# A change to a kernel

A Trainium2 kernel in Tile for eight cores. Each change is traced through the code before it is run; then its result is given, and at the end why.

## The inputs

From the reference program:

~~~python
kernel_name = 'mk_xattn_seq_d2_seqx_r4_074207'
~~~

The reference program's inputs, by name, type and shape, before any split over the cores:

~~~text
x: bfloat16 [2, 512, 1024]
ctx_4096: bfloat16 [2, 1024, 1024]
fside_BxSxS_0: bfloat16 [2, 512, 512]
L1_xattn_W1: bfloat16 [6, 6]
L1_xattn_g1: bfloat16 [6]
L1_xattn_b1: bfloat16 [6]
L1_xattn_W2: bfloat16 [3, 6]
L1_xattn_g2: bfloat16 [3]
L1_xattn_b2: bfloat16 [3]
L1_xattn_W3: bfloat16 [1, 3]
L1_xattn_g3: bfloat16 [1]
L1_xattn_b3: bfloat16 [1]
~~~

## The kernel

This version passes the check below.

~~~python
import functools
from concourse import bass, mybir
from concourse.libnrt import PhysicalAddress, get_dma_mask_from_physical, logical_to_physical_core_id
dt = mybir.dt
Alu = mybir.AluOpType
Act = mybir.ActivationFunctionType
AX = mybir.AxisListType
F32, BF, U16 = dt.float32, dt.bfloat16, dt.uint16
P = 128
BIG = float(2.0**100)
TINY = 1e-20
EPS = 1e-5
PI = 3.14159265358979
NTOT = 2 * 1024 * 30
def input_shard_spec():
    return {
        "ctx_4096": (("core_a",), None, None),
        "x": (("core_a",), None, ("core_b", "hbm")),
    }
@functools.cache
def _phys(node):
    return [logical_to_physical_core_id(lg, node, trn_type="TRN2") for lg in range(128)]
def _to(arm, sem, src, dst, j, engines=15, skip=0):
    ph = _phys(arm.node_id_4 & 1)
    lg = arm.logical % 128
    me, pd = ph[lg], ph[lg ^ j]
    free = get_dma_mask_from_physical(me, pd) & ~skip
    use = [e for e in range(16) if free >> e & 1]
    first = 2 * (lg % 8) % len(use)
    use = (use[first:] + use[:first])[:engines]
    assert len(use) == engines
    pa = PhysicalAddress.from_phys(pd)
    return bass.RemoteDMATransfer(
        dma_engine_mask=sum(1 << e for e in use),
        srcs=[bass.Src(src)],
        dsts=[bass.Dst(dst, rid=pa.rid, pnc=pa.pnc, write_sem=sem.sem)],
    )
POOL = [mybir.EngineType.Pool]
def to_rank0(tc, cc, sems, pieces, token, marks):
    for arm in tc.SwitchCoreId(POOL, n=256):
        r = arm.logical % 8
        if r == 0:
            continue
        for sem, piece, mark in zip(sems, pieces, marks):
            data = _to(arm, sem, piece[:, 0], piece[:, r], r, 2)
            cc.remote_dma_fused([data, _to(arm, sem, token, mark, 0, 14, data.dma_engine_mask)])
    for sem, piece, mark in zip(sems, pieces, marks):
        cc.wait_inc(sem, 14, acquire=[piece[:, 1:8], mark], expected_ns=3000)
ORD = (0, 2, 1, 3)
class Gather:
    def __init__(self, tc, cc, sems, full):
        self.tc, self.cc, self.sems, self.full = tc, cc, sems, full
    def _across(self, arm, h):
        f = self.full
        self.cc.remote_dma_fused([_to(arm, self.sems[h], f[:, h, 0], f[:, h, 1], 2)])
    def _pair(self, arm, h):
        f = self.full
        src, dst = (f[:, h, i : i + 2].rearrange("p a b -> p (a b)") for i in (0, 2))
        self.cc.remote_dma_fused([_to(arm, self.sems[2 + h], src, dst, 1)])
    def _wait(self, i, acquire):
        self.cc.wait_inc(self.sems[i], 15, acquire=[acquire], expected_ns=2000)
    def first(self):
        for arm in self.tc.SwitchCoreId(POOL, n=256):
            self._across(arm, 0)
        self._wait(0, self.full[:, 0, 1])
    def second(self):
        for arm in self.tc.SwitchCoreId(POOL, n=256):
            self._pair(arm, 0)
            self._across(arm, 1)
        self._wait(2, self.full[:, 0, 2:4].rearrange("p a b -> p (a b)"))
        self._wait(1, self.full[:, 1, 1])
    def third(self):
        for arm in self.tc.SwitchCoreId(POOL, n=256):
            self._pair(arm, 1)
        self._wait(3, self.full[:, 1, 2:4].rearrange("p a b -> p (a b)"))
def merge(*chains):
    cur = [[next(c), i, c] for i, c in enumerate(chains)]
    while cur:
        cur.sort(key=lambda e: e[:2])
        try:
            cur[0][0] = next(cur[0][2])
        except StopIteration:
            cur.pop(0)
def kernel(tc, ins, outs):
    nc = tc.nc
    x, ctx, fs, out = ins["x"], ins["ctx_4096"], ins["fside_BxSxS_0"], outs[0]
    V, S, G, T = nc.vector, nc.scalar, nc.gpsimd, nc.tensor
    with (
        tc.sbuf_pool(name="cst", bufs=1) as cp,
        tc.sbuf_pool(name="big", bufs=1) as bp,
        tc.sbuf_pool(name="big2", bufs=4) as bp2,
        tc.sbuf_pool(name="wrk", bufs=2) as wp,
        tc.psum_pool(name="psS", bufs=2) as ps2,
        tc.psum_pool(name="psq", bufs=2) as psq,
        tc.psum_pool(name="psw", bufs=2) as ps1,
    ):
        _n = [0]
        def ct(shape, d=F32, pool=cp):
            _n[0] += 1
            return pool.tile(shape, d, name=f"t{_n[0]}")
        def w(shape, d=F32):
            return ps1.tile(shape, d, name="w", tag="w")
        def wq(shape, d=F32):
            return psq.tile(shape, d, name="q", tag="q")
        pid = nc.sync.partition_id()
        b0 = pid % 2
        b1 = (pid // 2) % 2
        x_bf = ct([P, 4, 256], BF)
        w0 = ct([P, 4, 512], BF)
        w1 = ct([P, 4, 512], BF)
        prm_b = ct([P, 77], BF)
        cball = bp.tile([P, 4, 8, 256], BF, name="cball", tag="big")
        cb = [cball[:, j] for j in range(4)]
        for s in range(4):
            j0, j1 = ORD[s] & 1, ORD[s] >> 1
            off = 256 * (2 * (j1 + b1 * (1 - 2 * j1)) + j0 + b0 * (1 - 2 * j0))
            nc.sync.dma_start(out=cb[s], in_=ctx[0, :, bass.ds(off, 256)].rearrange("(k p) c -> p k c", p=P))
        nc.sync.dma_start(out=x_bf[:], in_=x[0].rearrange("(t p) c -> p t c", p=P))
        nc.sync.dma_start(out=w0[:], in_=fs[0].rearrange("(t p) c -> p t c", p=P))
        nc.sync.dma_start(out=w1[:], in_=fs[1].rearrange("(t p) c -> p t c", p=P))
        o = 0
        for nm, n in (("W1", 36), ("g1", 6), ("b1", 6), ("W2", 18), ("g2", 3), ("b2", 3), ("W3", 3), ("g3", 1), ("b3", 1)):
            t = ins["L1_xattn_" + nm]
            ap = t[:, :].flatten() if len(t.shape) == 2 else t[:]
            nc.sync.dma_start(out=prm_b[:, o : o + n], in_=ap.unsqueeze(0).broadcast_to([P, n]))
            o += n
        io = ct([P, P])
        G.iota(io[:], [[1, P]], base=0, channel_multiplier=0, allow_small_or_imprecise_dtypes=True)
        iob = ct([P, P], BF)
        G.iota(iob[:], [[1, P]], base=0, channel_multiplier=0, allow_small_or_imprecise_dtypes=True)
        pc = ct([P, 1])
        G.iota(pc[:], [[0, 1]], base=0, channel_multiplier=1, allow_small_or_imprecise_dtypes=True)
        nhalf = ct([P, P])
        G.memset(nhalf[:], -0.5)
        nhalfb = ct([P, P], BF)
        G.memset(nhalfb[:], -0.5)
        ones = ct([P, P])
        G.memset(ones[:], 1.0)
        ident = ct([P, P], BF)
        V.tensor_scalar(ident[:], io[:], pc[:, 0:1], None, op0=Alu.is_equal)
        J = ct([P, 64], BF)
        V.tensor_tensor(J[:], ident[:, 0:64], ident[:, 64:128], op=Alu.add)
        Jm = ct([P, 64], BF)
        V.tensor_copy(Jm[:], J[:])
        V.memset(Jm[:, 60:64], 0.0)
        identf = ct([64, 64])
        V.tensor_scalar(identf[:], io[0:64, 0:64], pc[0:64, 0:1], None, op0=Alu.is_equal)
        sphp = ct([P, 3, 64], BF)
        V.memset(sphp[:], 0.0)
        blk = ct([P, P])
        st3 = ct([P, 2])
        V.memset(st3[:], 0.0)
        hm = ct([P, 2])
        V.tensor_scalar(hm[:, 0:1], pc[:], 64.0, None, op0=Alu.is_lt)
        V.tensor_scalar(hm[:, 1:2], pc[:], 64.0, None, op0=Alu.is_ge)
        Jh = ct([P, 2, 64], BF)
        for h in range(2):
            V.tensor_scalar(Jh[:, h], J[:], hm[:, h : h + 1], None, op0=Alu.mult)
            V.tensor_scalar(blk[:, 64 * h : 64 * h + 64], ones[:, 0:64], hm[:, h : h + 1], 1.0 / NTOT, op0=Alu.mult, op1=Alu.mult)
        attx = ct([P, 2, 32], BF)
        G.memset(attx[:], 0.0)
        lox = ct([P, 4, 32], BF)
        G.memset(lox[:], 0.0)
        hix = ct([P, 4, 32], BF)
        G.memset(hix[:], 0.0)
        R = ct([P, 32, 64], BF)
        G.memset(R[:], 0.0)
        Y = [ct([P, 2, 4, 512], BF) for _ in range(5)]
        sta = [ct([P, 8, k]) for k in (6, 4, 2)]
        gath = ct([P, 4, 8, 256], BF)
        token = ct([P, 16], BF)
        G.memset(token[:], 0.0)
        marks = [ct([P, 16], BF) for _ in range(4)]
        with tc.collective(
            replica_groups=[list(range(8))],
            shared_outs=[t[:] for t in Y + sta + marks + [gath]],
            sems=27,
        ) as cc:
            Sp = [ps2.tile([P, 1024], F32, name="Sp", tag="S") for _ in range(2)]
            cen = ct([P, 2, 3])
            xtab = ct([P, 8, 3], BF)
            rl = ct([P, 4, 256], BF)
            prm = ct([P, 77])
            pW1 = prm[:, 0:36].rearrange("p (o i) -> p o i", o=6)
            pg1, pb1 = prm[:, 36:42], prm[:, 42:48]
            pW2 = prm[:, 48:66].rearrange("p (q o) -> p q o", q=3)
            pg2, pb2, pW3, pg3, pb3 = prm[:, 66:69], prm[:, 69:72], prm[:, 72:75], prm[:, 75:76], prm[:, 76:77]
            v = [[ct([P, 8]) for _ in range(4)] for _ in range(2)]
            idx = [ct([P, 32], U16) for _ in range(2)]
            mask = [ct([P, 1024], BF) for _ in range(2)]
            def warm(n):
                d = w([P, 4, 128])
                for _ in range(n):
                    T.matmul(d[:], iob[:], iob[:].unsqueeze(1).broadcast_to([P, 4, 128]), start=True, stop=True)
            def scores(j):
                for t in range(2):
                    o_ = Sp[t][:, j * 256 : (j + 1) * 256]
                    for k in range(8):
                        T.matmul(o_, cb[0][:, k, t * 128 : (t + 1) * 128], cb[j][:, k, :], start=(k == 0 and j % 2 == 0), stop=False)
            def norms(j, rows, stop=False):
                for t in range(2):
                    for i, s_ in enumerate(rows):
                        lh = nhalf if s_.dtype == F32 else nhalfb
                        T.matmul(Sp[t][:, j * 256 : (j + 1) * 256], lh[:], s_, start=False, stop=stop and i == len(rows) - 1)
            def split(s_):
                hi_, lo_ = ct([P, 256], BF), ct([P, 256], BF)
                S.copy(hi_[:], s_)
                G.tensor_tensor(lo_[:], s_, hi_[:], op=Alu.subtract)
                return [hi_[:], lo_[:]]
            def chain_s():
                yield 10.0
                warm(8)
                yield 13.0
                sq = [bp2.tile([P, 8, 256], F32, name="sq", tag="sq") for _ in range(4)]
                sqa = [ct([P, 256]) for _ in range(4)]
                S.activation(sq[0][:], cb[0], Act.Square)
                scores(0)
                n = 4
                while n:
                    G.tensor_tensor(sq[0][:, 0:n], sq[0][:, 0:n], sq[0][:, n : 2 * n], op=Alu.add)
                    n //= 2
                for j in (1, 2):
                    S.activation(sq[j][:], cb[j], Act.Square)
                    scores(j)
                    V.tensor_reduce(sqa[j][:], sq[j][:].rearrange("p k c -> p c k"), axis=AX.X, op=Alu.add)
                s3 = sq[3]
                scores(3)
                S.activation(s3[:, 0:4], cb[3][:, 0:4], Act.Square)
                s1 = split(sqa[1][:])
                s0 = split(sq[0][:, 0])
                S.activation(s3[:, 4:8], cb[3][:, 4:8], Act.Square)
                V.tensor_reduce(sqa[3][:], s3[:].rearrange("p k c -> p c k"), axis=AX.X, op=Alu.add)
                norms(1, s1)
                norms(0, s0, True)
                s2 = split(sqa[2][:])
                S.activation(rl[:, 0:2], x_bf[:, 0:2], Act.Relu, scale=99.0)
                G.tensor_tensor(rl[:, 0:2], rl[:, 0:2], x_bf[:, 0:2], op=Alu.add)
                S.activation(rl[:, 2:4], x_bf[:, 2:4], Act.Relu, scale=99.0)
                yield 23.0
                norms(2, s2)
                norms(3, [sqa[3][:]], True)
                yield 24.2
                for t in range(2):
                    sa = bp2.tile([P, 2, 1024], F32, name="Sa", tag="sq")
                    Sa.append([sa[:, i] for i in range(2)])
                for t in range(2):
                    V.max(v[t][0][:], Sp[t][:])
                    V.match_replace(Sa[t][0], v[t][0][:], Sp[t][:], -BIG)
                    yield 27.3 + 2.3 * t
                    S.activation(mask[t][:], Sa[t][0], Act.Relu, scale=-1.0 / BIG)
                for t in range(2):
                    V.max_index(idx[t][:, 0:8], v[t][0][:], Sp[t][:])
                yield 31.9
                xtp = w([P, 8, 3])
                for a in range(8):
                    T.matmul(xtp[:, a, :], cb[a // 2][0:3, 0, (a % 2) * 128 : (a % 2) * 128 + 128], ident[0:3, 0:3], start=True, stop=True)
                S.copy(xtab[:], xtp[:])
                S.copy(cen[:], xtp[:, 0:2, :])
            Sa = []
            lo_u = [ct([P, 32], U16) for _ in range(2)]
            hi_u = [ct([P, 32], U16) for _ in range(2)]
            lo = [ct([P, 32], BF) for _ in range(2)]
            hi = [ct([P, 32], BF) for _ in range(2)]
            xyz = ct([P, 3, 2, 30])
            def knock(t, r):
                if 1 <= r < 3:
                    V.match_replace(Sa[t][r % 2], v[t][r][:], Sa[t][(r - 1) % 2], -BIG)
            def passes(t, r):
                s0, n = r * 8, (8 if r < 3 else 6)
                if r:
                    src = Sa[t][(r - 1) % 2]
                    V.max(v[t][r][:], src)
                    V.max_index(idx[t][:, s0 : s0 + 8], v[t][r][:], src)
                knock(t, r)
                sl = slice(s0, s0 + n)
                V.tensor_scalar(lo_u[t][:, sl], idx[t][:, sl], 127, None, op0=Alu.bitwise_and)
                V.tensor_scalar(hi_u[t][:, sl], idx[t][:, sl], 7, None, op0=Alu.logical_shift_right)
                V.tensor_copy(lo[t][:, sl], lo_u[t][:, sl])
                V.tensor_copy(hi[t][:, sl], hi_u[t][:, sl])
            def fetch1(t, r):
                s0, n = r * 8, (8 if r < 3 else 6)
                lbp = ps2.tile([P, 8, P], F32, name="lbp", tag="S")
                for i in range(n):
                    T.matmul(lbp[:, i, :], lo[t][:, s0 + i : s0 + i + 1].broadcast_to([P, P]), ident[:], start=True, stop=True)
                lbs = wp.tile([P, 8, P], BF, name="lbs", bufs=3)
                S.copy(lbs[:, 0:n, :], lbp[:, 0:n, :])
                return lbs
            def fetch2(t, r, lbs):
                s0, n = r * 8, (8 if r < 3 else 6)
                sl = slice(s0, s0 + n)
                oh = wp.tile([P, 8, P], BF, name="oh")
                V.tensor_scalar(oh[:, 0:n, :], lbs[:, 0:n, :], pc[:, 0:1], None, op0=Alu.is_equal)
                vp = w([P, 8, 8, 3])
                for i in range(n):
                    T.matmul(vp[:, i], oh[:, i, :], xtab[:], start=True, stop=True)
                ah = wp.tile([P, 8, 8], F32, name="ah")
                V.tensor_tensor(
                    ah[:, 0:n, :],
                    hi[t][:, sl].unsqueeze(2).broadcast_to([P, n, 8]),
                    io[:, 0:8].unsqueeze(1).broadcast_to([P, n, 8]),
                    op=Alu.is_equal,
                )
                return vp, ah
            def fetch3(t, r, vp, ah):
                s0, n = r * 8, (8 if r < 3 else 6)
                sl = slice(s0, s0 + n)
                va = wp.tile([P, 3, 8, 8], F32, name="va")
                V.tensor_tensor(
                    va[:, :, 0:n, :],
                    vp[:, 0:n].rearrange("p s a c -> p c s a"),
                    ah[:, 0:n, :].unsqueeze(1).broadcast_to([P, 3, n, 8]),
                    op=Alu.mult,
                )
                V.tensor_reduce(xyz[:, :, t, sl], va[:, :, 0:n, :], axis=AX.X, op=Alu.add)
            def neighbours(t0):
                todo = [(t, r) for r in range(4) for t in range(2)]
                n = len(todo)
                st = []
                for i in range(n + 3):
                    if i < n:
                        passes(*todo[i])
                        st.append(fetch1(*todo[i]))
                        t0 += 0.35 if i < 2 else 3.75 if i < 6 else 2.6
                        yield t0
                    if 2 <= i < n + 2:
                        st[i - 2] = fetch2(*todo[i - 2], st[i - 2])
                        t0 += 0.55
                        yield t0
                    if i >= 3:
                        fetch3(*todo[i - 3], *st[i - 3])
                        t0 += 0.55
                        yield t0
            AttT = ct([P, 8, 256], BF)
            K1a = ct([P, 6, 64], BF)
            K1b = ct([64, 6, 64], BF)
            K2 = ct([P, 3, 4, 64], BF)
            K3 = ct([P, 2, 64], BF)
            g1c, b1c = ct([P, 3]), ct([P, 3])
            g2c, b2c = ct([P, 2]), ct([P, 2])
            def chain_k():
                yield 34.0
                G.tensor_copy(prm[:], prm_b[:])
                H = (slice(0, 64), slice(64, 128))
                sb = ct([P, 6])
                A = ct([P, 6, 3])
                G.tensor_tensor(sb[:], pW1[:, :, 3], pW1[:, :, 4], op=Alu.add)
                G.tensor_tensor(sb[:], sb[:], pW1[:, :, 5], op=Alu.add)
                G.tensor_scalar(sb[:], sb[:], 1.0 / 3.0, None, op0=Alu.mult)
                G.tensor_tensor(A[:], pW1[:, :, 0:3], pW1[:, :, 3:6], op=Alu.add)
                G.tensor_tensor(A[:], A[:], sb[:].unsqueeze(2).broadcast_to([P, 6, 3]), op=Alu.subtract)
                G.tensor_scalar(A[:, :, 1:3], A[:, :, 1:3], 2.0, None, op0=Alu.mult)
                Ac = ct([P, 6])
                w2c = ct([P, 3, 4])
                w3c = ct([P, 2])
                for t_ in (w2c, g2c, b2c, w3c):
                    G.memset(t_[:], 0.0)
                for h in range(2):
                    G.tensor_copy(Ac[H[h]], A[H[h], :, h])
                    G.tensor_copy(g1c[H[h]], pg1[H[h]].rearrange("p (t h) -> p h t", h=2)[:, h])
                    G.tensor_copy(b1c[H[h]], pb1[H[h]].rearrange("p (t h) -> p h t", h=2)[:, h])
                    G.tensor_copy(w2c[H[h], :, 0:3], pW2[H[h]].rearrange("p q (t h) -> p h t q", h=2)[:, h])
                    n2 = 2 - h
                    for c_, p_ in ((g2c, pg2), (b2c, pb2), (w3c, pW3)):
                        G.tensor_copy(c_[H[h], 0:n2], p_[H[h], h : h + 2 * n2 - 1 : 2])
                Jp, Jl = Jm[:].unsqueeze(1), Jm[0:64].unsqueeze(1)
                G.tensor_tensor(K1a[:], Jp.broadcast_to([P, 6, 64]), Ac[:].unsqueeze(2).broadcast_to([P, 6, 64]), op=Alu.mult)
                G.tensor_tensor(K1b[:], Jl.broadcast_to([64, 6, 64]), A[0:64, :, 2].unsqueeze(2).broadcast_to([64, 6, 64]), op=Alu.mult)
                w2v = w2c[:].rearrange("p t q -> p (t q)")
                G.tensor_tensor(
                    K2[:].rearrange("p t q s -> p (t q) s"), Jp.broadcast_to([P, 12, 64]), w2v.unsqueeze(2).broadcast_to([P, 12, 64]), op=Alu.mult
                )
                G.tensor_tensor(K3[:], Jp.broadcast_to([P, 2, 64]), w3c[:].unsqueeze(2).broadcast_to([P, 2, 64]), op=Alu.mult)
            hots = []
            TA = 31.3 + 30.0
            done = []
            def chain_a():
                t0 = 31.3
                yield t0
                for t0 in neighbours(t0):
                    yield t0
                done.append(t0)
                pre = ct([P, 1])
                S.activation(pre[:], ones[:, 0:1], Act.Sqrt)
                rel = ct([P, 3, 2, 30])
                V.tensor_tensor(rel[:], xyz[:], cen[:].rearrange("p t c -> p c t").unsqueeze(3).broadcast_to([P, 3, 2, 30]), op=Alu.subtract)
                rf = rel[:].rearrange("p c t s -> p c (t s)")
                X_, Y_, Z_ = rf[:, 0], rf[:, 1], rf[:, 2]
                xab = ct([P, 60])
                S.activation(xab[:], X_, Act.Abs)
                sq3 = ct([P, 3, 60])
                V.tensor_tensor(sq3[:], rf, rf, op=Alu.mult)
                neg = ct([P, 60])
                sgn = ct([P, 60])
                off = ct([P, 60])
                G.tensor_scalar(neg[:], X_, 0.0, None, op0=Alu.is_lt)
                G.tensor_scalar(off[:], Y_, 0.0, PI, op0=Alu.is_ge, op1=Alu.mult)
                G.tensor_scalar(sgn[:], neg[:], -2.0, 1.0, op0=Alu.mult, op1=Alu.add)
                G.tensor_scalar(off[:], off[:], 1.0, -PI / 2, op0=Alu.mult, op1=Alu.add)
                G.tensor_tensor(off[:], off[:], neg[:], op=Alu.mult)
                s2 = ct([P, 60])
                r2 = ct([P, 60])
                RT = ct([P, 3, 60])
                V.tensor_tensor(s2[:], sq3[:, 0], sq3[:, 1], op=Alu.add)
                V.tensor_tensor(r2[:], s2[:], sq3[:, 2], op=Alu.add)
                V.tensor_scalar(RT[:, 0], s2[:], TINY, None, op0=Alu.max)
                V.tensor_scalar(RT[:, 1], r2[:], TINY, None, op0=Alu.max)
                V.scalar_tensor_tensor(RT[:, 2], s2[:], TINY, sq3[:, 2], op0=Alu.max, op1=Alu.add)
                SQ = ct([P, 3, 60])
                S.activation(SQ[:], RT[:], Act.Sqrt)
                S.copy(sphp[:, 0, 0:60], SQ[:, 1])
                yield t0 + 2.2
                den = ct([P, 2, 60])
                V.tensor_tensor(den[:, 0], xab[:], SQ[:, 0], op=Alu.add)
                V.tensor_tensor(den[:, 1], SQ[:, 2], SQ[:, 0], op=Alu.add)
                rat = ct([P, 2, 60])
                rec = ct([P, 2, 60])
                V.reciprocal(rec[:], den[:])
                V.tensor_tensor(rat[:], rec[:], rf[:, 1:3], op=Alu.mult)
                at = ct([P, 2, 60])
                S.activation(at[:], rat[:], Act.Arctan)
                yield t0 + 4.4
                V.scalar_tensor_tensor(sphp[:, 1, 0:60], r2[:], TINY, at[:, 1], op0=Alu.is_ge, op1=Alu.mult)
                ph = ct([P, 60])
                V.tensor_tensor(ph[:], at[:, 0], sgn[:], op=Alu.mult)
                V.tensor_tensor(ph[:], ph[:], off[:], op=Alu.add)
                V.scalar_tensor_tensor(sphp[:, 2, 0:60], s2[:], TINY, ph[:], op0=Alu.is_ge, op1=Alu.mult)
                def all_reduce(st, buf, sem):
                    inc = cc.remote_dma_broadcast_einops(buf[:], st[:], remote_sem=sem, repeat="R p f -> S p R f")
                    cc.wait_inc(sem, inc if isinstance(inc, int) else 16, acquire=[buf[:]], expected_ns=2500)
                def sum_up(buf, k, tp):
                    rs = ct([P, k])
                    V.tensor_reduce(rs[:], buf[:].rearrange("p r k -> p k r"), axis=AX.X, op=Alu.add)
                    T.matmul(tp, blk[:], rs[:], start=True, stop=True)
                def affine(mv, g, b, n):
                    st = ct([P, 2 * n])
                    V.tensor_copy(st[:], mv)
                    m, e2 = st[:, 0:n], st[:, n : 2 * n]
                    mm = ct([P, n])
                    V.tensor_tensor(mm[:], m, m, op=Alu.mult)
                    var = ct([P, n])
                    V.tensor_tensor(var[:], e2, mm[:], op=Alu.subtract)
                    ve = ct([P, n])
                    V.tensor_scalar(ve[:], var[:], 0.0, EPS, op0=Alu.max, op1=Alu.add)
                    rs = ct([P, n])
                    if n == 1:
                        G.tensor_tensor(rs[:], ve[:], nhalf[:, 0:1], op=Alu.pow)
                    else:
                        sd = ct([P, n])
                        S.activation(sd[:], ve[:], Act.Sqrt)
                        V.reciprocal(rs[:], sd[:])
                    sc = ct([P, n])
                    V.tensor_tensor(sc[:], rs[:], g, op=Alu.mult)
                    mc = ct([P, n])
                    V.tensor_tensor(mc[:], m, sc[:], op=Alu.mult)
                    sh = ct([P, n])
                    V.tensor_tensor(sh[:], b, mc[:], op=Alu.subtract)
                    return sc, sh
                MA = ps2.tile([P, 1024], F32, name="MA", tag="S")
                MB = ps2.tile([P, 1024], F32, name="MB", tag="S")
                T.matmul(MA[:, 0:128], sphp[:, 0:2].rearrange("p c s -> p (c s)"), ident[:], start=True, stop=True)
                T.matmul(MA[0:64, 128:256], sphp[:, 2], ident[:], start=True, stop=True)
                spT = ct([P, 2, 128], BF)
                S.copy(spT[:, 0], MA[:, 0:128])
                V.tensor_copy(spT[0:64, 1], MA[0:64, 128:256])
                H1 = MA[:, 512:896].rearrange("p (t n) -> p t n", t=3)
                for ot in range(3):
                    T.matmul(H1[:, ot], K1a[:, 2 * ot : 2 * ot + 2].rearrange("p o s -> p (o s)"), spT[:, 0], start=True, stop=False)
                    T.matmul(H1[:, ot], K1b[:, 2 * ot : 2 * ot + 2].rearrange("p o s -> p (o s)"), spT[0:64, 1], start=False, stop=True)
                yield t0 + 6.6
                junk = ct([P, 3, 128], BF)
                st1 = ct([P, 6])
                V.tensor_reduce(st1[:, 0:3], H1, axis=AX.X, op=Alu.add)
                for ot in range(3):
                    S.activation(junk[:, ot], H1[:, ot], Act.Square, accum_out=st1[:, 3 + ot : 4 + ot])
                all_reduce(st1, sta[0], cc.sems[20])
                yield t0 + 8.6
                sum_up(sta[0], 6, MA[:, 256:262])
                sc1, sh1 = affine(MA[:, 256:262], g1c[:], b1c[:], 3)
                yield t0 + 10.6
                z1 = ct([P, 3, 128])
                u1 = ct([P, 3, 128], BF)
                H2 = MB[:, 0:256].rearrange("p (t n) -> p t n", t=2)
                for ot in range(3):
                    S.activation(z1[:, ot], H1[:, ot], Act.Identity, scale=sc1[:, ot : ot + 1], bias=sh1[:, ot : ot + 1])
                    V.scalar_tensor_tensor(u1[:, ot], z1[:, ot], 0.2, z1[:, ot], op0=Alu.mult, op1=Alu.max)
                for q in range(2):
                    for ot in range(3):
                        T.matmul(H2[:, q], K2[:, ot, 2 * q : 2 * q + 2].rearrange("p q s -> p (q s)"), u1[:, ot], start=(ot == 0), stop=(ot == 2))
                yield t0 + 12.0
                st2 = ct([P, 4])
                V.tensor_reduce(st2[:, 0:2], H2, axis=AX.X, op=Alu.add)
                for q in range(2):
                    S.activation(junk[:, q], H2[:, q], Act.Square, accum_out=st2[:, 2 + q : 3 + q])
                all_reduce(st2, sta[1], cc.sems[21])
                yield t0 + 14.8
                sum_up(sta[1], 4, MB[:, 256:260])
                sc2, sh2 = affine(MB[:, 256:260], g2c[:], b2c[:], 2)
                yield t0 + 16.6
                z2 = ct([P, 2, 128])
                u2 = ct([P, 2, 128], BF)
                H3 = MB[0:64, 512:640]
                for q in range(2):
                    S.activation(z2[:, q], H2[:, q], Act.Identity, scale=sc2[:, q : q + 1], bias=sh2[:, q : q + 1])
                    V.scalar_tensor_tensor(u2[:, q], z2[:, q], 0.2, z2[:, q], op0=Alu.mult, op1=Alu.max)
                for q in range(2):
                    T.matmul(H3, K3[:, q], u2[:, q], start=(q == 0), stop=(q == 1))
                yield t0 + 17.8
                V.tensor_reduce(st3[0:64, 0:1], H3, axis=AX.X, op=Alu.add)
                S.activation(junk[0:64, 0], H3, Act.Square, accum_out=st3[0:64, 1:2])
                all_reduce(st3, sta[2], cc.sems[22])
                yield t0 + 20.2
                sum_up(sta[2], 2, MB[:, 640:642])
                sc3, sh3 = affine(MB[:, 640:642], pg3, pb3, 1)
                yield t0 + 22.0
                warm(6)
                z3 = ct([64, 128])
                u3 = ct([64, 128])
                V.tensor_scalar(z3[:], H3, sc3[0:64, 0:1], sh3[0:64, 0:1], op0=Alu.mult, op1=Alu.add)
                V.scalar_tensor_tensor(u3[:], z3[:], 0.2, z3[:], op0=Alu.mult, op1=Alu.max)
                T.matmul(MB[:, 704:768], u3[:], identf[:], start=True, stop=True)
                lg = MB[:, 704:764].rearrange("p (t s) -> p t s", t=2)
                yield t0 + 22.8
                warm(5)
                nm = ct([P, 2])
                V.tensor_reduce(nm[:], lg, axis=AX.X, op=Alu.max, negate=True)
                ex = ct([P, 2, 30])
                zs = ct([P, 2])
                for t in range(2):
                    S.activation(ex[:, t], lg[:, t], Act.Exp, bias=nm[:, t : t + 1], accum_out=zs[:, t : t + 1])
                rz = ct([P, 2])
                V.reciprocal(rz[:], zs[:])
                yield t0 + 23.8
                for t in range(2):
                    V.tensor_scalar(attx[:, t, 0:30], ex[:, t], rz[:, t : t + 1], None, op0=Alu.mult)
                aTp = MA[:, 320:384]
                for r in range(4):
                    T.matmul(MA[32 * r : 32 * r + 32, 320:384], attx[:, r // 2], Jh[:, r % 2], start=True, stop=True)
                warm(4)
                aT = ct([P, 64], BF)
                S.copy(aT[:], aTp)
                yield t0 + 24.6
                ahT, BT = hots
                for r in range(4):
                    g = slice(32 * r, 32 * r + 32)
                    V.tensor_tensor(R[g, 8 * r : 8 * r + 8], ahT[g], aT[g].unsqueeze(1).broadcast_to([32, 8, 64]), op=Alu.mult)
                yield t0 + 26.0
                AttV = AttT[:].rearrange("p a (r n) -> p n r a", r=4)
                for q in range(4):
                    dp = w([P, 16, 4, 8])
                    for i in range(16):
                        n4 = q * 16 + i
                        T.matmul(dp[:, i], BT[:, n4, :], R[:, :, n4], start=True, stop=True)
                    for r in range(4):
                        (S.copy if r % 2 else V.tensor_copy)(AttV[:, q * 16 : q * 16 + 16, r], dp[:, :, r])
            fin = []
            def chain_c():
                tc0 = TA + 0.3
                yield tc0
                for t in range(2):
                    for h in range(2):
                        G.tensor_scalar(lox[:, 2 * t + h, 0:30], lo[t][:, 0:30], hm[:, h : h + 1], None, op0=Alu.mult)
                        G.tensor_scalar(hix[:, 2 * t + h, 0:30], hi[t][:, 0:30], hm[:, h : h + 1], None, op0=Alu.mult)
                yield tc0 + 3
                loT = ct([P, 64])
                hiT = ct([P, 64], BF)
                for s_, d_ in ((lox, loT), (hix, hiT)):
                    tp = w([P, 64])
                    T.matmul(tp[:], s_[:].rearrange("p r j -> p (r j)"), J[:], start=True, stop=True)
                    S.copy(d_[:], tp[:])
                yield tc0 + 4.6
                ahT = ct([P, 8, 64], BF)
                BT = bp.tile([P, 64, P], BF, name="BT", tag="big")
                hots.extend((ahT, BT))
                V.tensor_tensor(
                    ahT[:],
                    hiT[:].unsqueeze(1).broadcast_to([P, 8, 64]),
                    iob[:, 0:8].unsqueeze(2).broadcast_to([P, 8, 64]),
                    op=Alu.is_equal,
                )
                n4 = 0
                for at_, dve, pool in (
                    (5.5, 5, 1), (6.2, 0, 1), (6.8, 4, 1), (7.3, 8, 1), (8.7, 0, 1), (9.3, 3, 1), (10.0, 0, 2), (11.0, 0, 1),
                    (11.8, 4, 1), (12.7, 8, 1), (14.5, 0, 1), (15.2, 3, 1), (16.5, 0, 2), (18.4, 8, 3), (22.4, 3, 0), (23.0, 64, 0),
                ):
                    yield TA + at_
                    for eng, k in ((V, dve), (G, pool)):
                        for _ in range(k):
                            if n4 < 64:
                                eng.tensor_scalar(BT[:, n4], iob[:], loT[:, n4 : n4 + 1], None, op0=Alu.is_equal)
                                n4 += 1
            Wt = [ct([P, 4, 512], BF) for _ in range(2)]
            M = ct([P, 8, 256], BF)
            def turn(i, c0=0, c1=4):
                for c in range(c0, c1):
                    wps = wq([P, 512], BF)
                    for o4 in range(4):
                        T.transpose(wps[:, o4 * 128 : o4 * 128 + 128], (w0, w1)[i][:, o4, c * 128 : c * 128 + 128], ident[:])
                    S.copy(Wt[i][:, c, :], wps[:])
            def left(m, pts, rl, wt, dst):
                yp = wq([P, 512])
                for c in range(4):
                    if c >= 2:
                        T.matmul(yp[:], pts[:, c, m * 128 : m * 128 + 128], wt[:, c, :], start=False, stop=False)
                    T.matmul(yp[:], rl[:, c, m * 128 : m * 128 + 128], wt[:, c, :], start=(c == 0), stop=(c == 3))
                    if c == 1:
                        yield
                S.activation(dst[:, m, 0], yp[:], Act.Copy, scale=0.01 / 9.0)
                yield
            def all_of(g):
                for _ in g:
                    pass
            ga = [Gather(tc, cc, cc.sems[4 * i : 4 * i + 4], Y[i]) for i in range(5)]
            def chain_p():
                yield 22.9
                turn(0, 0, 2)
                yield 24.5
                turn(0, 2, 4)
                all_of(left(0, x_bf, rl, Wt[0], Y[0]))
                yield 28.0
                ga[0].first()
                all_of(left(1, x_bf, rl, Wt[0], Y[0]))
                turn(1)
                yield 30.0
                ga[0].second()
                yield 32.0
                ga[0].third()
            def chain_m():
                for t in range(2):
                    yield (27.9, 32.4)[t]
                    for q in range(2):
                        mp = w([P, 4, P])
                        for i in range(4):
                            k = q * 4 + i
                            T.matmul(mp[:, i, :], mask[t][:, k * 128 : k * 128 + 128], ident[:], start=True, stop=(k != t))
                            if k == t:
                                T.matmul(mp[:, i, :], ident[:], ident[:], start=False, stop=True)
                        S.copy(M[:, q * 4 : q * 4 + 4, t * 128 : t * 128 + 128], mp[:])
            def mix(q, o4, k, y, rhs, stop):
                T.matmul(
                    q[:, o4 % 2],
                    y[:, k % 2, k // 2, o4 * 128 : o4 * 128 + 128],
                    rhs[:, k, :],
                    start=False,
                    stop=stop,
                )
            def open_mix(pts, y, rhs, own=(0, 1)):
                qs = []
                for b in range(2):
                    q = wq([P, 2, 256])
                    for o4 in (2 * b, 2 * b + 1):
                        T.matmul(q[:, o4 % 2], ident[:], pts[:, o4, :], start=(o4 % 2 == 0), stop=False)
                        for k in own:
                            mix(q, o4, k, y, rhs, False)
                    qs.append(q)
                return qs
            def chain_b():
                pts = x_bf
                tb = 35.4
                for blk in range(4):
                    yield tb - 1.5
                    npts = ct([P, 4, 256], BF)
                    nrl = ct([P, 4, 256], BF) if blk < 3 else None
                    qs = open_mix(pts, Y[blk], M)
                    for o4 in range(4):
                        yield tb + 0.2 + 0.9 * o4
                        b, c = o4 // 2, slice(o4, o4 + 1)
                        for k in range(2, 8):
                            mix(qs[b], o4, k, Y[blk], M, o4 % 2 == 1 and k == 7)
                        if o4 % 2:
                            c = slice(2 * b, 2 * b + 2)
                            S.copy(npts[:, c], qs[b][:])
                            if blk < 3:
                                S.activation(nrl[:, c], qs[b][:], Act.Relu, scale=99.0)
                                if b == 0:
                                    G.tensor_tensor(nrl[:, c], nrl[:, c], npts[:, c], op=Alu.add)
                    pts = npts
                    if blk < 3:
                        yield tb + 4.6
                        for i, _ in enumerate(left(0, npts, nrl, Wt[1], Y[blk + 1])):
                            yield tb + 5.4 + i
                        g = left(1, npts, nrl, Wt[1], Y[blk + 1])
                        next(g)
                        yield tb + 7.4
                        ga[blk + 1].first()
                        all_of(g)
                        yield tb + 9.0
                        ga[blk + 1].second()
                        yield tb + 11.0
                        ga[blk + 1].third()
                    else:
                        for m in range(2):
                            yield tb + 4.6 + 0.3 * m
                            xp = wq([P, 512], BF)
                            for c in range(4):
                                T.transpose(xp[:, c * 128 : c * 128 + 128], npts[:, c, m * 128 : m * 128 + 128], ident[:])
                            S.copy(Y[4][:, m, 0], xp[:])
                        yield tb + 5.8
                        ga[4].first()
                        ga[4].second()
                        yield tb + 9.0
                        ga[4].third()
                    tb += 13.4
                fin.append(pts)
            fin = []
            with tc.manual_schedule():
                merge(chain_s(), chain_a(), chain_p(), chain_m(), chain_k(), chain_b(), chain_c())
            pts = fin[0]
            for o4 in range(4):
                q = wq([P, 2, 256])
                T.matmul(q[:, o4 % 2], ident[:], pts[:, o4, :], start=True, stop=False)
                for k in range(8):
                    mix(q, o4, k, Y[4], AttT, k == 7)
                S.copy(gath[:, o4, 0], q[:, o4 % 2])
            to_rank0(tc, cc, cc.sems[23:27], [gath[:, c] for c in range(4)], token[:], [m[:] for m in marks])
        with tc.If(pid == 0):
            for c in range(4):
                nc.sync.dma_start(out=out[:, c * 128 : c * 128 + 128, :].rearrange("b p (r n) -> p b r n", r=4), in_=gath[:, c].rearrange("p (b r) n -> p b r n", b=2))
~~~

## The check

Each version is built for the chip and then run in the instruction-level simulator with its race detector on. The run must end, and the outputs must be finite and agree with the reference within bounds. A version can fail by a data race, a semaphore race, a deadlock, NaN or inf, wrong values, a read of memory that it has not written, or a refusal by the build. The simulator fills memory that was never written with NaN and refuses most reads of bytes that still belong to an earlier tile. Tile gives a tile its slot at its first write; tiles of one tag take their slots in the order in which the code first writes them, while other ready work may be reordered; a deadlock over slots is found when the kernel is built.

## Change 1, to the kernel above

~~~diff
--- before.py
+++ after.py
@@ -148,8 +148,9 @@
         sphp = ct([P, 3, 64], BF)
         V.memset(sphp[:], 0.0)
         blk = ct([P, P])
-        st3 = ct([P, 2])
-        V.memset(st3[:], 0.0)
+        st3 = [ct([P, 1]) for _ in range(2)]
+        for t in st3:
+            V.memset(t[:], 0.0)
         hm = ct([P, 2])
         V.tensor_scalar(hm[:, 0:1], pc[:], 64.0, None, op0=Alu.is_lt)
         V.tensor_scalar(hm[:, 1:2], pc[:], 64.0, None, op0=Alu.is_ge)
@@ -166,7 +167,7 @@
         R = ct([P, 32, 64], BF)
         G.memset(R[:], 0.0)
         Y = [ct([P, 2, 4, 512], BF) for _ in range(5)]
-        sta = [ct([P, 8, k]) for k in (6, 4, 2)]
+        sta = [ct([P, 8, k]) for k in (3, 3, 2, 2, 1, 1)]
         gath = ct([P, 4, 8, 256], BF)
         token = ct([P, 16], BF)
         G.memset(token[:], 0.0)
@@ -174,7 +175,7 @@
         with tc.collective(
             replica_groups=[list(range(8))],
             shared_outs=[t[:] for t in Y + sta + marks + [gath]],
-            sems=27,
+            sems=30,
         ) as cc:
             Sp = [ps2.tile([P, 1024], F32, name="Sp", tag="S") for _ in range(2)]
             cen = ct([P, 2, 3])
@@ -246,7 +247,7 @@
                 for t in range(2):
                     V.max(v[t][0][:], Sp[t][:])
                     V.match_replace(Sa[t][0], v[t][0][:], Sp[t][:], -BIG)
-                    yield 27.3 + 2.3 * t
+                    yield 27.2 + 2.5 * t
                     S.activation(mask[t][:], Sa[t][0], Act.Relu, scale=-1.0 / BIG)
                 for t in range(2):
                     V.max_index(idx[t][:, 0:8], v[t][0][:], Sp[t][:])
@@ -371,14 +372,13 @@
                 )
                 G.tensor_tensor(K3[:], Jp.broadcast_to([P, 2, 64]), w3c[:].unsqueeze(2).broadcast_to([P, 2, 64]), op=Alu.mult)
             hots = []
-            TA = 31.3 + 30.0
-            done = []
+            TA = 64.2
             def chain_a():
                 t0 = 31.3
                 yield t0
                 for t0 in neighbours(t0):
                     yield t0
-                done.append(t0)
+                t0 = TA
                 pre = ct([P, 1])
                 S.activation(pre[:], ones[:, 0:1], Act.Sqrt)
                 rel = ct([P, 3, 2, 30])
@@ -424,21 +424,24 @@
                 V.tensor_tensor(ph[:], at[:, 0], sgn[:], op=Alu.mult)
                 V.tensor_tensor(ph[:], ph[:], off[:], op=Alu.add)
                 V.scalar_tensor_tensor(sphp[:, 2, 0:60], s2[:], TINY, ph[:], op0=Alu.is_ge, op1=Alu.mult)
-                def all_reduce(st, buf, sem):
-                    inc = cc.remote_dma_broadcast_einops(buf[:], st[:], remote_sem=sem, repeat="R p f -> S p R f")
-                    cc.wait_inc(sem, inc if isinstance(inc, int) else 16, acquire=[buf[:]], expected_ns=2500)
-                def sum_up(buf, k, tp):
-                    rs = ct([P, k])
-                    V.tensor_reduce(rs[:], buf[:].rearrange("p r k -> p k r"), axis=AX.X, op=Alu.add)
-                    T.matmul(tp, blk[:], rs[:], start=True, stop=True)
-                def affine(mv, g, b, n):
-                    st = ct([P, 2 * n])
-                    V.tensor_copy(st[:], mv)
-                    m, e2 = st[:, 0:n], st[:, n : 2 * n]
+                def all_reduce(st, i):
+                    for h in range(2):
+                        sem, buf = cc.sems[20 + 2 * i + h], sta[2 * i + h]
+                        inc = cc.remote_dma_broadcast_einops(buf[:], st[h][:], remote_sem=sem, repeat="R p f -> S p R f")
+                        cc.wait_inc(sem, inc if isinstance(inc, int) else 16, acquire=[buf[:]], expected_ns=2500)
+                def affine(i, n, mv, g, b):
+                    def mean(h):
+                        rs = ct([P, n])
+                        V.tensor_reduce(rs[:], sta[2 * i + h][:].rearrange("p r k -> p k r"), axis=AX.X, op=Alu.add)
+                        o_ = mv[:, h * n : h * n + n]
+                        T.matmul(o_, blk[:], rs[:], start=True, stop=True)
+                        return o_
+                    m = ct([P, n])
+                    V.tensor_copy(m[:], mean(0))
                     mm = ct([P, n])
-                    V.tensor_tensor(mm[:], m, m, op=Alu.mult)
+                    V.tensor_tensor(mm[:], m[:], m[:], op=Alu.mult)
                     var = ct([P, n])
-                    V.tensor_tensor(var[:], e2, mm[:], op=Alu.subtract)
+                    V.tensor_tensor(var[:], mean(1), mm[:], op=Alu.subtract)
                     ve = ct([P, n])
                     V.tensor_scalar(ve[:], var[:], 0.0, EPS, op0=Alu.max, op1=Alu.add)
                     rs = ct([P, n])
@@ -451,66 +454,67 @@
                     sc = ct([P, n])
                     V.tensor_tensor(sc[:], rs[:], g, op=Alu.mult)
                     mc = ct([P, n])
-                    V.tensor_tensor(mc[:], m, sc[:], op=Alu.mult)
+                    V.tensor_tensor(mc[:], m[:], sc[:], op=Alu.mult)
                     sh = ct([P, n])
                     V.tensor_tensor(sh[:], b, mc[:], op=Alu.subtract)
                     return sc, sh
                 MA = ps2.tile([P, 1024], F32, name="MA", tag="S")
                 MB = ps2.tile([P, 1024], F32, name="MB", tag="S")
                 T.matmul(MA[:, 0:128], sphp[:, 0:2].rearrange("p c s -> p (c s)"), ident[:], start=True, stop=True)
-                T.matmul(MA[0:64, 128:256], sphp[:, 2], ident[:], start=True, stop=True)
+                T.matmul(MB[0:64, 128:256], sphp[:, 2], ident[:], start=True, stop=True)
                 spT = ct([P, 2, 128], BF)
                 S.copy(spT[:, 0], MA[:, 0:128])
-                V.tensor_copy(spT[0:64, 1], MA[0:64, 128:256])
-                H1 = MA[:, 512:896].rearrange("p (t n) -> p t n", t=3)
+                V.tensor_copy(spT[0:64, 1], MB[0:64, 128:256])
+                S.activation(pre[:], ones[:, 0:1], Act.Sqrt)
+                H1 = [MA[:, 384:512], MA[:, 512:640], MA[:, 640:768]]
                 for ot in range(3):
-                    T.matmul(H1[:, ot], K1a[:, 2 * ot : 2 * ot + 2].rearrange("p o s -> p (o s)"), spT[:, 0], start=True, stop=False)
-                    T.matmul(H1[:, ot], K1b[:, 2 * ot : 2 * ot + 2].rearrange("p o s -> p (o s)"), spT[0:64, 1], start=False, stop=True)
+                    T.matmul(H1[ot], K1a[:, 2 * ot : 2 * ot + 2].rearrange("p o s -> p (o s)"), spT[:, 0], start=True, stop=False)
+                    T.matmul(H1[ot], K1b[:, 2 * ot : 2 * ot + 2].rearrange("p o s -> p (o s)"), spT[0:64, 1], start=False, stop=True)
                 yield t0 + 6.6
                 junk = ct([P, 3, 128], BF)
-                st1 = ct([P, 6])
-                V.tensor_reduce(st1[:, 0:3], H1, axis=AX.X, op=Alu.add)
-                for ot in range(3):
-                    S.activation(junk[:, ot], H1[:, ot], Act.Square, accum_out=st1[:, 3 + ot : 4 + ot])
-                all_reduce(st1, sta[0], cc.sems[20])
+                st1 = [ct([P, 3]) for _ in range(2)]
+                S.activation(junk[:, 0], H1[0], Act.Square, accum_out=st1[1][:, 0:1])
+                V.tensor_reduce(st1[0][:, 1:3], MA[:, 512:768].rearrange("p (t n) -> p t n", t=2), axis=AX.X, op=Alu.add)
+                V.tensor_reduce(st1[0][:, 0:1], H1[0], axis=AX.X, op=Alu.add)
+                for ot in (1, 2):
+                    S.activation(junk[:, ot], H1[ot], Act.Square, accum_out=st1[1][:, ot : ot + 1])
+                all_reduce(st1, 0)
                 yield t0 + 8.6
-                sum_up(sta[0], 6, MA[:, 256:262])
-                sc1, sh1 = affine(MA[:, 256:262], g1c[:], b1c[:], 3)
+                sc1, sh1 = affine(0, 3, MA[:, 256:262], g1c[:], b1c[:])
                 yield t0 + 10.6
                 z1 = ct([P, 3, 128])
                 u1 = ct([P, 3, 128], BF)
-                H2 = MB[:, 0:256].rearrange("p (t n) -> p t n", t=2)
+                H2 = [MB[:, 0:128], MB[:, 768:896]]
                 for ot in range(3):
-                    S.activation(z1[:, ot], H1[:, ot], Act.Identity, scale=sc1[:, ot : ot + 1], bias=sh1[:, ot : ot + 1])
+                    S.activation(z1[:, ot], H1[ot], Act.Identity, scale=sc1[:, ot : ot + 1], bias=sh1[:, ot : ot + 1])
                     V.scalar_tensor_tensor(u1[:, ot], z1[:, ot], 0.2, z1[:, ot], op0=Alu.mult, op1=Alu.max)
                 for q in range(2):
                     for ot in range(3):
-                        T.matmul(H2[:, q], K2[:, ot, 2 * q : 2 * q + 2].rearrange("p q s -> p (q s)"), u1[:, ot], start=(ot == 0), stop=(ot == 2))
+                        T.matmul(H2[q], K2[:, ot, 2 * q : 2 * q + 2].rearrange("p q s -> p (q s)"), u1[:, ot], start=(ot == 0), stop=(ot == 2))
                 yield t0 + 12.0
-                st2 = ct([P, 4])
-                V.tensor_reduce(st2[:, 0:2], H2, axis=AX.X, op=Alu.add)
+                st2 = [ct([P, 2]) for _ in range(2)]
                 for q in range(2):
-                    S.activation(junk[:, q], H2[:, q], Act.Square, accum_out=st2[:, 2 + q : 3 + q])
-                all_reduce(st2, sta[1], cc.sems[21])
+                    V.tensor_reduce(st2[0][:, q : q + 1], H2[q], axis=AX.X, op=Alu.add)
+                    S.activation(junk[:, q], H2[q], Act.Square, accum_out=st2[1][:, q : q + 1])
+                all_reduce(st2, 1)
                 yield t0 + 14.8
-                sum_up(sta[1], 4, MB[:, 256:260])
-                sc2, sh2 = affine(MB[:, 256:260], g2c[:], b2c[:], 2)
+                sc2, sh2 = affine(1, 2, MB[:, 256:260], g2c[:], b2c[:])
                 yield t0 + 16.6
                 z2 = ct([P, 2, 128])
                 u2 = ct([P, 2, 128], BF)
                 H3 = MB[0:64, 512:640]
                 for q in range(2):
-                    S.activation(z2[:, q], H2[:, q], Act.Identity, scale=sc2[:, q : q + 1], bias=sh2[:, q : q + 1])
+                    S.activation(z2[:, q], H2[q], Act.Identity, scale=sc2[:, q : q + 1], bias=sh2[:, q : q + 1])
                     V.scalar_tensor_tensor(u2[:, q], z2[:, q], 0.2, z2[:, q], op0=Alu.mult, op1=Alu.max)
                 for q in range(2):
                     T.matmul(H3, K3[:, q], u2[:, q], start=(q == 0), stop=(q == 1))
                 yield t0 + 17.8
-                V.tensor_reduce(st3[0:64, 0:1], H3, axis=AX.X, op=Alu.add)
-                S.activation(junk[0:64, 0], H3, Act.Square, accum_out=st3[0:64, 1:2])
-                all_reduce(st3, sta[2], cc.sems[22])
+                V.tensor_reduce(st3[0][0:64], H3, axis=AX.X, op=Alu.add)
+                S.activation(junk[0:64, 0], H3, Act.Square, accum_out=st3[1][0:64])
+                S.activation(pre[:], ones[:, 0:1], Act.Exp)
+                all_reduce(st3, 2)
                 yield t0 + 20.2
-                sum_up(sta[2], 2, MB[:, 640:642])
-                sc3, sh3 = affine(MB[:, 640:642], pg3, pb3, 1)
+                sc3, sh3 = affine(2, 1, MB[:, 640:642], pg3, pb3)
                 yield t0 + 22.0
                 warm(6)
                 z3 = ct([64, 128])
@@ -542,7 +546,8 @@
                 ahT, BT = hots
                 for r in range(4):
                     g = slice(32 * r, 32 * r + 32)
-                    V.tensor_tensor(R[g, 8 * r : 8 * r + 8], ahT[g], aT[g].unsqueeze(1).broadcast_to([32, 8, 64]), op=Alu.mult)
+                    (G if r == 0 else V).tensor_tensor(R[g, 8 * r : 8 * r + 8], ahT[g], aT[g].unsqueeze(1).broadcast_to([32, 8, 64]), op=Alu.mult)
+                warm(4)
                 yield t0 + 26.0
                 AttV = AttT[:].rearrange("p a (r n) -> p n r a", r=4)
                 for q in range(4):
@@ -550,8 +555,7 @@
                     for i in range(16):
                         n4 = q * 16 + i
                         T.matmul(dp[:, i], BT[:, n4, :], R[:, :, n4], start=True, stop=True)
-                    for r in range(4):
-                        (S.copy if r % 2 else V.tensor_copy)(AttV[:, q * 16 : q * 16 + 16, r], dp[:, :, r])
+                    (S.copy if q % 2 else V.tensor_copy)(AttV[:, q * 16 : q * 16 + 16], dp[:])
             fin = []
             def chain_c():
                 tc0 = TA + 0.3
@@ -619,14 +623,17 @@
                 yield 28.0
                 ga[0].first()
                 all_of(left(1, x_bf, rl, Wt[0], Y[0]))
-                turn(1)
                 yield 30.0
                 ga[0].second()
                 yield 32.0
                 ga[0].third()
+                yield 33.8
+                turn(1, 0, 2)
+                yield 36.0
+                turn(1, 2, 4)
             def chain_m():
                 for t in range(2):
-                    yield (27.9, 32.4)[t]
+                    yield (27.9, 30.3)[t]
                     for q in range(2):
                         mp = w([P, 4, P])
                         for i in range(4):
@@ -711,7 +718,7 @@
                 for k in range(8):
                     mix(q, o4, k, Y[4], AttT, k == 7)
                 S.copy(gath[:, o4, 0], q[:, o4 % 2])
-            to_rank0(tc, cc, cc.sems[23:27], [gath[:, c] for c in range(4)], token[:], [m[:] for m in marks])
+            to_rank0(tc, cc, cc.sems[26:30], [gath[:, c] for c in range(4)], token[:], [m[:] for m in marks])
         with tc.If(pid == 0):
             for c in range(4):
                 nc.sync.dma_start(out=out[:, c * 128 : c * 128 + 128, :].rearrange("b p (r n) -> p b r n", r=4), in_=gath[:, c].rearrange("p (b r) n -> p b r n", b=2))
~~~

### Trace

1. The hunks in order.
   - `st3` becomes two [P,1] tiles, zeroed.
   - `sta` becomes six buffers with k = 3,3,2,2,1,1, and `sems` goes from 27 to 30.
   - The `chain_s` yields become 27.2 and 29.7.
   - `TA` becomes 64.2, and `chain_a` sets `t0 = TA` after `neighbours`.
   - `all_reduce`/`affine` send sums and squares separately on sems 20..25.
   - The second transpose moves to `MB[0:64, 128:256]`. `H1` sits at MA 384:768 and `H2` at MB 0:128 and 768:896. Extra `pre` activations are added.
   - One `R` product moves to G, a `warm(4)` is added, and `AttV` is copied whole per q.
   - `turn(1)` leaves the 28.0 segment and becomes `turn(1, 0, 2)` at 33.8 and `turn(1, 2, 4)` at 36.0 (pool tag "q").
   - The second `chain_m` trip moves from 32.4 to 30.3.
   - `to_rank0` takes sems 26:30.

2. Statistics tiles. `V.memset(t[:], 0.0)` writes both [P,1] tiles. `V.tensor_reduce(st3[0][0:64], H3, ...)` and `accum_out=st3[1][0:64]` then fill rows 0..63, so rows 64..127 are zero when sent. `st1[0]` gets columns 1:3 and then 0:1. `st1[1]` gets column 0 and then columns 1 and 2. `st2` gets q = 0 and 1 in each half. Every byte is written before its broadcast.

3. Semaphores. Gathers use `4 * i : 4 * i + 4` for i = 0..4, so 0..19. `20 + 2 * i + h` gives 20,21 / 22,23 / 24,25. `to_rank0` takes 26..29. Thirty are requested and none is shared. Could waiting on h = 0 before sending h = 1 hang? Each rank sends its h = 0 before waiting on it, so no cycle arises there. Each buffer is written by one broadcast only, which leaves no reuse race.

4. PSUM columns. MA's banks split at column 512. MA 0:128, means 256:262, `aTp` 320:384 and `H1[0]` 384:512 are in bank 0; `H1[1]` and `H1[2]` at 512:768 are in bank 1. Each `H1[ot]` pair is issued start then accumulate, with no other start between them. The later mean matmul does start in bank 0, but the Trainium skill's PSUM page says such a start clears bits and not data, so `H1[0]` keeps its values for `z1`. In MB, `H2[0]` 0:128, the spherical block 128:256 and means 256:260 are in bank 0; `H3` 512:640, means 640:642, logits 704:768 and `H2[1]` 768:896 are in bank 1. No ranges overlap. `mean(1)` writes after `m` is copied, and Tile serialises same-bank accesses of two engines.

5. New operands. `V.tensor_tensor(var[:], mean(1), mm[:], ...)` has one PSUM input. The G product reads `ahT`, `aT` and writes `R`, all in SBUF. `AttV[:, q * 16 : q * 16 + 16]` is [P,16,4,8] against `dp` [P,16,4,8]: three free dims each. The extra `pre` writes are never read.

6. `merge` order for masks. `mask[0]` is emitted at 27.2 before its use at 27.9. `mask[1]` is emitted at 29.7 before its use at 30.3. `M` is complete before `open_mix` at 33.9. `xtp` takes tag "w" at 31.9, after the `mp` tiles have their copies. Nothing is left open on this tag.

7. `TA`. `neighbours` runs from 31.3 through 0.7 + 15 + 5.2 + 8.8 = 29.7 to 61.0, and then the yields start from 64.2. `chain_c` extends `hots` after 69.1. `ahT, BT = hots` comes after 88.8. The last BT batch is at 86.6. Names and bytes are ready in time.

8. Tag "q" has `bufs=2`, and one tile is one bank. Its users are `turn`, `left`, `open_mix` and the final transposes. Emission by `merge` near block 0, with tb = 35.4, is as follows.
   - 33.8, `chain_p`: `turn(1, 0, 2)` takes two q tiles, each closed by `S.copy(Wt[i][:, c, :], wps[:])`. Next key 36.0.
   - 33.9, `chain_b` (`tb - 1.5`): `open_mix` first-writes `qs[0]` and `qs[1]`. Both slots are now held. Next key 35.6.
   - 35.6: o4 = 0 mixes k = 2..7 into `qs[0]`. There is no copy, since `if o4 % 2` is false. Next key 36.5.
   - 36.0 is below 36.5, so `chain_p` emits `turn(1, 2, 4)`: `wps = wq([P, 512], BF)` and `T.transpose(wps...)`, a third live q tile.
   - 36.5: o4 = 1 mixes into `qs[0]`, then `S.copy(npts[:, c], qs[b][:])`, its first possible release. `qs[1]` frees only after 38.3.

9. Can that third tile get a slot? `qs[0]` is free only after the six o4 = 1 matmuls and the two ScalarE reads. Those matmuls stand on TensorE behind the eight transposes of `turn(1, 2, 4)`. The transpose waits for the release, and the release waits for matmuls behind the transpose. The TensorE page states that only LDWEIGHTS is pulled ahead and that MATMULs stay in program order, so the hardware does not break the cycle.

10. Could the scheduler move the o4 = 1 mixes ahead of the blocked transposes? Ordinarily other ready work may be reordered. This region is under `with tc.manual_schedule()`, whose body is not printed. The rest of the region is sized as if order were kept: `lbs` has `bufs=3`, exactly the three live in `neighbours` (i, i-1, i-2), and `ah` has two for i-2 and i-3. In the earlier placement, `turn(1)` at 28.0 fell before `open_mix`, and no q tile was requested between 33.9 and 38.3. The name, `merge` and these counts point to code order per engine.

11. Remaining q users. In later blocks `left` runs at tb + 4.6 and beyond, after both mixes are copied, and the next `open_mix` is at tb + 11.9. `Wt[1]` is first read at 40.0, after 36.0 in the code, so the data order is sound. Only the 36.0 segment conflicts.

12. Weighing. The statistics split, PSUM map, semaphores and timing of `hots` all hold. The one fault is the q-slot cycle at 36.0, certain if `manual_schedule` keeps emission order and avoided only if the scheduler may hoist the mixes. The forecast is a slot deadlock, found at build.

Verdict before the run: it deadlocks (chance of passing: 27 in 100).

### Result

The version deadlocked.

~~~text
concourse.bass_interp.DeadlockException: Deadlock detected!
Tile q_1612 (needed by I-1613, InstMatmult from kernel.py::601) is waiting for a slot of tag 'q' (without tag= or offset=, a tile's tag is its name) of pool 'psq' (bufs=2); all of that tag's slots are held by q_1545, q_1552.
If the tiles on a line above must be live at the same time, raise bufs= for their tag or give some of them another tag.
Core 0, ins I-1614, InstMatmult from kernel.py::601 deadlocked waiting for instruction I-1613, InstMatmult from kernel.py::601 to start in instruction I-1614
Core 0, ins I-1615, InstMatmult from kernel.py::601 deadlocked waiting for instruction I-1614, InstMatmult from kernel.py::601 to start in instruction I-1615
Core 0, ins I-1617, InstTensorCopy from kernel.py::602 deadlocked waiting for instruction I-1614, InstMatmult from kernel.py::601 to complete in instruction I-1617
Core 0, ins I-1617, InstTensorCopy from kernel.py::602 deadlocked waiting for instruction I-1616, InstMatmult from kernel.py::601 to complete in instruction I-1617
Core 0, ins I-1617, InstTensorCopy from kernel.py::602 deadlocked waiting for instruction I-1615, InstMatmult 
~~~

## Trying a fix

Steps 8 and 9 found it. q_1612, needed by I-1613 (line 601), is the first `wps` of `turn(1, 2, 4)`; q_1545 and q_1552, six matmuls apart, are `qs[0]` and `qs[1]`. `yield 36.0` sets it off. Both transpose groups must precede 33.9. The message is cut at its end.

~~~diff
--- before.py
+++ after.py
@@ -630,5 +630,5 @@
                 yield 33.8
                 turn(1, 0, 2)
-                yield 36.0
+                yield 33.85
                 turn(1, 2, 4)
             def chain_m():
~~~

Key 33.85 lies below 33.9, so all four `wps` tiles are copied out before `open_mix` takes both q slots. No q tile is then requested until 40.0, after the 38.3 copies, and `Wt[1]` is complete before `left` reads it. No tile or byte is added. The remaining risk is a second fault that the build hid, in the split statistics or the wider `AttV` copy; steps 2 to 7 found none. Chance of passing: 88 in 100.

The patched version passed the check.

The run confirms that the slot cycle is gone and that nothing else in the change fails the check; the patched version was not run on a chip. The patch cures the fault and gives up the separate place of the second half, now right behind the first. "Both transpose groups must precede 33.9" is false: by the same count, any key above 36.5 and below 40.0 would also serve. `qs[0]` is copied out in the 36.5 segment, and `turn` needs only one slot at a time, since each `wps` is closed by its own copy; `left` first reads `Wt[1]` at 40.0.

## Why change 1 failed

The deciding rule, from the message and the code: under `manual_schedule`, a third live tile of a two-slot tag cannot start if both releases need work written behind it on the same in-order engine. Before the change, `turn(1)` stood in the 28.0 segment, ahead of `open_mix`, and its tiles were closed by their own copies before both slots were held.

On a chip. The build stops while the instructions are being ordered, so no program exists and nothing reaches a chip.

The trace in hindsight. Steps 8 and 9 decided it. The message bears out their counts, and it settles the doubt of step 10 that the mixes might be hoisted; that step was a guess about `manual_schedule`, whose body is not printed.

Step 3 asks about "waiting on h = 0 before sending h = 1". Here `cc.wait_inc` without `block_collective=True` executes nothing and itself holds no engine; this core's later accesses to the `acquire=` buffer wait for the count. The conclusion of no hang stands for that reason.

Step 7 says "the yields start from 64.2"; `t0` is 64.2, but the first yield after it is `t0 + 2.2`, 66.4. Its other sums recount correctly.

Step 8's list of the users of tag `q` leaves out the loop after the region, `q = wq([P, 2, 256])`. Each of its four tiles is closed by its own `S.copy(gath[:, o4, 0], q[:, o4 % 2])`, so the forecast does not change, and the patched version passes with that loop as it is.

To carry over. When a block of work moves to a later place in a hand-ordered schedule, list the tiles of its pool tag that are live at the new place, and check that they leave a slot free, or that one of their releases needs nothing written behind the moved block on the same in-order engine.
